# A change to a kernel

A Trainium2 kernel in Tile for eight cores. Each change is traced through the code before it is run; then its result is given, and at the end why.

## The inputs

From the reference program:

~~~python
kernel_name = 'mk_xattn_ffn_d1_seqx_r4_959b85'
~~~

The reference program's inputs, by name, type and shape, before any split over the cores:

~~~text
x: bfloat16 [4, 512, 256]
ctx_512: bfloat16 [4, 1024, 128]
L0_xattn_Wk: bfloat16 [256, 256]
L0_xattn_bk: bfloat16 [256]
L0_xattn_Wq: bfloat16 [256, 256]
L0_xattn_bq: bfloat16 [256]
L0_xattn_Wv: bfloat16 [256, 256]
L0_xattn_bv: bfloat16 [256]
L0_xattn_Wck: bfloat16 [128, 256]
L0_xattn_bck: bfloat16 [256]
L0_xattn_Wcq: bfloat16 [256, 256]
L0_xattn_bcq: bfloat16 [256]
L0_xattn_Wcv: bfloat16 [128, 256]
L0_xattn_bcv: bfloat16 [256]
L0_xattn_Wp: bfloat16 [256, 256]
L0_xattn_bp: bfloat16 [256]
L0_ffn_router_scale: bfloat16 [256]
L0_ffn_router_w: bfloat16 [256, 8]
L0_ffn_gating_w: bfloat16 [8, 2, 512, 256]
L0_ffn_linear_w: bfloat16 [8, 512, 256]
L0_ffn_per_expert_scale: bfloat16 [8]
~~~

## The kernel

This version passes the check below.

~~~python
from concourse import bass, mybir
from concourse.kernels.custom_comms.mesh import tile_mesh_allgather_device
F32 = mybir.dt.float32
BF = mybir.dt.bfloat16
HF = mybir.dt.float16
U32 = mybir.dt.uint32
AF = mybir.ActivationFunctionType
ALU = mybir.AluOpType
AX = mybir.AxisListType
GROUPS = [list(range(8))]
BIG = 65504.0
SHIFT_SELF = 2.0
SHIFT_CROSS = 6.0
def input_shard_spec():
    return {
        "x": (("core_a", "core_b"), None, None),
        "ctx_512": (("core_a", "core_b"), None, None),
        "L0_ffn_gating_w": (("core_a", "core_b", "hbm"), None, None, None),
    }
def bc(ap, dim, n):
    if not isinstance(ap, bass.AP):
        ap = ap[:]
    ap = ap.unsqueeze(dim)
    sh = list(ap.shape)
    sh[dim] = n
    return ap.broadcast_to(sh)
def kernel(tc, ins, outs):
    nc = tc.nc
    out = outs[0]
    PE, V, S, G = nc.tensor, nc.vector, nc.scalar, nc.gpsimd
    pid = nc.partition_id()
    r = pid % 2
    L = lambda n: ins["L0_xattn_" + n]
    FW = lambda n: ins["L0_ffn_" + n]
    with (
        tc.sbuf_pool(name="c", bufs=1) as c,
        tc.sbuf_pool(name="p", bufs=3) as pp,
        tc.psum_pool(name="ps", bufs=2) as psp,
        tc.psum_pool(name="pa", bufs=2) as pap,
        tc.psum_pool(name="pm", bufs=2) as pmp,
    ):
        def slot(dt=F32):
            return psp.tile([128, 2, 512 if dt == F32 else 1024], dt, name="s" + str(dt)[-2:], tag="s")
        def misc(dt=F32):
            return pmp.tile([128, 512 if dt == F32 else 1024], dt, name="m" + str(dt)[-2:], tag="m")
        x_sb = c.tile([128, 4, 256], BF, name="x_sb")
        xv = ins["x"][0].rearrange("(t p) d -> p t d", p=128)
        ctx_sb = c.tile([128, 8, 128], BF, name="ctx_sb")
        W = {}
        for nm in ("Wk", "Wq", "Wcq", "Wck", "Wv", "Wcv", "Wp"):
            W[nm] = c.tile([128, L(nm).shape[0] // 128, 256], BF, name=nm)
        vecs = c.tile([16, 128], BF, name="vecs")
        def ldw(eng, nm):
            eng.dma_start(out=W[nm][:], in_=L(nm).rearrange("(k p) n -> p k n", p=128))
        def ldv(eng, i, t):
            eng.dma_start(out=vecs[2 * i:2 * i + 2, :], in_=t.rearrange("(k p) -> k p", p=128))
        nc.sync.dma_start(out=x_sb[:, 0:2], in_=xv[:, 0:2])
        nc.scalar.dma_start(out=x_sb[:, 2:4], in_=xv[:, 2:4])
        ldv(G, 0, L("bq"))
        ldv(G, 1, L("bk"))
        ldv(G, 2, L("bcq"))
        ldv(G, 3, L("bck"))
        ldw(nc.sync, "Wq")
        ldw(nc.scalar, "Wk")
        nc.sync.dma_start(out=ctx_sb[:], in_=ins["ctx_512"][0].rearrange("(p t) d -> p t d", p=128))
        ldw(nc.scalar, "Wck")
        ldw(nc.sync, "Wcq")
        ldw(nc.sync, "Wv")
        ldw(nc.sync, "Wcv")
        ldv(nc.sync, 4, FW("router_scale"))
        ldv(nc.sync, 5, L("bv"))
        ldv(nc.sync, 6, L("bcv"))
        gw = c.tile([128, 8, 256], BF, name="gw")
        nc.sync.dma_start(out=gw[:], in_=FW("gating_w")[0].rearrange("g (b p) d -> p (g b) d", p=128))
        ldw(nc.sync, "Wp")
        xo = c.tile([128, 2, 256], BF, name="xo")
        xov = ins["x"][0].rearrange("(c p two) d -> two p c d", two=2, p=128)
        nc.sync.dma_start(out=xo[:], in_=xov[bass.ds(r, 1)].squeeze(0))
        bpb = c.tile([128, 256], BF, name="bpb")
        nc.sync.dma_start(out=bpb[:], in_=bc(L("bp"), 0, 128))
        pes = c.tile([128, 8], BF, name="pes")
        nc.sync.dma_start(out=pes[:], in_=bc(FW("per_expert_scale"), 0, 128))
        rw = c.tile([128, 2, 8], BF, name="rw")
        nc.sync.dma_start(out=rw[:], in_=FW("router_w").rearrange("(k p) e -> p k e", p=128))
        lw = c.tile([128, 8, 4, 256], BF, name="lw")
        for e in range(0, 8, 2):
            nc.sync.dma_start(out=lw[:, e:e + 2], in_=FW("linear_w")[e:e + 2].rearrange("e (b p) d -> p e b d", p=128))
        half = c.tile([128, 4], F32, name="half")
        G.memset(half[:], -0.5)
        idf = c.tile([128, 128], F32, name="idf")
        G.memset(idf[:], 1.0)
        G.affine_select(out=idf[:], in_=idf[:], pattern=[[-1, 128]], compare_op=ALU.is_equal, fill=0.0, base=0,
                        channel_multiplier=1)
        identh = c.tile([128, 128], HF, name="identh")
        G.tensor_copy(out=identh[:], in_=idf[:])
        ident = c.tile([128, 128], BF, name="ident")
        G.tensor_copy(out=ident[:], in_=idf[:])
        hm = c.tile([128, 8], F32, name="hm")
        V.tensor_reduce(out=hm[:], in_=idf[:].rearrange("p (h s) -> p h s", s=16), axis=AX.X, op=ALU.add)
        hmask = c.tile([128, 8], HF, name="hmask")
        V.tensor_copy(out=hmask[:], in_=hm[:])
        tri = c.tile([128, 128], F32, name="tri")
        G.memset(tri[:], BIG)
        G.affine_select(out=tri[:], in_=tri[:], pattern=[[1, 128]], compare_op=ALU.is_ge, fill=0.0, base=0,
                        channel_multiplier=-1)
        msk = c.tile([128, 64], HF, name="msk")
        G.tensor_copy(out=msk[:], in_=tri[:, bass.ds(r, 64, step=2)])
        psA = [c.tile([128, 4, 256], HF, name=f"psA{i}") for i in range(2)]
        psB = [c.tile([128, 2, 512], HF, name=f"psB{i}") for i in range(2)]
        for t in psA + psB:
            G.memset(t[:, :, 0:64], 0.0)
        va = c.tile([128, 4, 16, 17], HF, name="va")
        vca = c.tile([128, 8, 16, 17], HF, name="vca")
        G.memset(va[:, :, :, 16:17], 1.0)
        G.memset(vca[:, :, :, 16:17], 1.0)
        io8 = c.tile([128, 8], F32, name="io8")
        G.iota(io8[:], pattern=[[1, 8]], base=0, channel_multiplier=0, allow_small_or_imprecise_dtypes=True)
        def ln_stats(src_list, nm):
            n = len(src_list)
            st = c.tile([128, n, 6], F32, name=nm + "st")
            mv = c.tile([128, n, 2], F32, name=nm + "mv")
            rs = c.tile([128, n], F32, name=nm + "rs")
            ve = c.tile([128, n], F32, name=nm + "ve")
            for t in range(n):
                V.bn_stats(out=st[:, t], in_=src_list[t])
            for t in range(n):
                V.bn_aggr(out=mv[:, t], in_=st[:, t])
            V.tensor_scalar(out=ve[:], in0=mv[:, :, 1], scalar1=1e-5, scalar2=None, op0=ALU.add)
            G.tensor_tensor(out=rs[:], in0=ve[:], in1=half[:, 0:n], op=ALU.pow)
            return mv, rs
        mv1, rs1 = ln_stats([x_sb[:, t] for t in range(4)], "l1")
        xn = c.tile([128, 4, 256], HF, name="xn")
        xnT = c.tile([128, 2, 512], HF, name="xnT")
        for t in range(4):
            V.tensor_scalar(out=xn[:, t], in0=x_sb[:, t], scalar1=mv1[:, t, 0:1], scalar2=rs1[:, t:t + 1],
                            op0=ALU.subtract, op1=ALU.mult)
        for hf in range(2):
            xps = misc(HF)
            for t in range(2):
                for kc in range(2):
                    PE.transpose(xps[:, kc * 256 + t * 128:kc * 256 + t * 128 + 128],
                                 xn[:, 2 * hf + t, kc * 128:(kc + 1) * 128], identh[:])
            src = xps[:, 0:512].rearrange("p (k t) -> p k t", k=2)
            if hf == 0:
                V.tensor_copy(out=xnT[:, :, 0:256], in_=src)
            else:
                S.copy(out=xnT[:, :, 256:512], in_=src)
        vps = misc(BF)
        PE.transpose(vps[:, 0:8], vecs[0:8, :], ident[0:8, 0:8])
        vec = c.tile([128, 8], F32, name="vec")
        V.tensor_copy(out=vec[:], in_=vps[:, 0:8])
        qT = {"s": c.tile([128, 2, 256], HF, name="qTs"), "c": c.tile([128, 2, 256], HF, name="qTc")}
        qz = {"s": c.tile([128, 2, 8, 256], HF, name="qzs"), "c": c.tile([128, 2, 8, 256], HF, name="qzc")}
        kT = c.tile([128, 2, 512], HF, name="kT")
        kcT = c.tile([128, 2, 1024], HF, name="kcT")
        def proj_q(nm, wn, b0, ct, eng, meng):
            qp = misc()
            for kc in range(2):
                PE.matmul(qp[:, 0:256], lhsT=W[wn][:, kc, ct * 128:(ct + 1) * 128],
                          rhs=xnT[:, kc, bass.ds(r, 256, step=2)], start=kc == 0, stop=kc == 1)
            if eng is V:
                V.tensor_scalar(out=qT[nm][:, ct], in0=qp[:, 0:256], scalar1=vec[:, b0 + ct:b0 + ct + 1],
                                scalar2=None, op0=ALU.add)
            else:
                S.activation(out=qT[nm][:, ct], in_=qp[:, 0:256], func=AF.Identity, bias=vec[:, b0 + ct:b0 + ct + 1])
            for h in range(0, 8, 4):
                meng.tensor_tensor(out=qz[nm][:, ct, h:h + 4], in0=bc(qT[nm][:, ct], 1, 4),
                                   in1=bc(hmask[:, h:h + 4], 2, 256), op=ALU.mult)
        def proj_k(ct, eng):
            kp = misc()
            for kc in range(2):
                PE.matmul(kp[:], lhsT=W["Wk"][:, kc, ct * 128:(ct + 1) * 128], rhs=xnT[:, kc], start=kc == 0,
                          stop=kc == 1)
            if eng is V:
                V.tensor_scalar(out=kT[:, ct], in0=kp[:], scalar1=vec[:, 2 + ct:3 + ct], scalar2=None, op0=ALU.add)
            else:
                S.activation(out=kT[:, ct], in_=kp[:], func=AF.Identity, bias=vec[:, 2 + ct:3 + ct])
        proj_q("s", "Wq", 0, 0, V, V)
        proj_k(0, S)
        proj_q("s", "Wq", 0, 1, V, V)
        proj_k(1, S)
        def proj_v(t0):
            vp = misc()
            for t in range(2):
                for kc in range(2):
                    PE.matmul(vp[:, t * 256:(t + 1) * 256], lhsT=xnT[:, kc, (t0 + t) * 128:(t0 + t + 1) * 128],
                              rhs=W["Wv"][:, kc], start=(kc == 0 and t == 0), stop=kc == 1, skip_group_check=True)
            V.tensor_copy(out=va[:, t0:t0 + 2, :, 0:16], in_=vp[:].rearrange("p (t h d) -> p t h d", t=2, d=16))
        proj_v(0)
        proj_v(2)
        ctxT = c.tile([128, 1024], BF, name="ctxT")
        def bg_front():
            cps = misc(BF)
            for t in range(8):
                PE.transpose(cps[:, t * 128:(t + 1) * 128], ctx_sb[:, t], ident[:])
            V.tensor_copy(out=ctxT[:], in_=cps[:])
            yield
            proj_q("c", "Wcq", 4, 0, V, G)
            yield
            for ct in range(2):
                for hf in range(2):
                    kp = misc()
                    PE.matmul(kp[:], lhsT=W["Wck"][:, 0, ct * 128:(ct + 1) * 128],
                              rhs=ctxT[:, hf * 512:(hf + 1) * 512], start=True, stop=True)
                    V.tensor_scalar(out=kcT[:, ct, hf * 512:(hf + 1) * 512], in0=kp[:],
                                    scalar1=vec[:, 6 + ct:7 + ct], scalar2=None, op0=ALU.add)
                    yield
                if ct == 0:
                    proj_q("c", "Wcq", 4, 1, V, G)
                    yield
            for t in range(0, 8, 2):
                vp = misc()
                for j in range(2):
                    PE.matmul(vp[:, j * 256:(j + 1) * 256], lhsT=ctxT[:, (t + j) * 128:(t + j + 1) * 128],
                              rhs=W["Wcv"][:, 0], start=j == 0, stop=True, skip_group_check=True)
                V.tensor_copy(out=vca[:, t:t + 2, :, 0:16], in_=vp[:].rearrange("p (t h d) -> p t h d", t=2, d=16))
                yield
        gmine = c.tile([128, 2048], BF, name="gmine")
        gT = c.tile([128, 8, 2048], BF, name="gT")
        res = c.tile([128, 2, 256], F32, name="res")
        rws = c.tile([128, 2, 2, 8], BF, name="rws")
        def bg_w():
            for kc in range(2):
                gp = misc(BF)
                for b in range(8):
                    PE.transpose(gp[:, b * 128:b * 128 + 128], gw[:, b, kc * 128:(kc + 1) * 128], ident[:])
                V.tensor_copy(out=gmine[:, kc * 1024:(kc + 1) * 1024], in_=gp[:])
                yield
            tile_mesh_allgather_device(tc, gT[:], gmine[:], "R p f -> S p R f", replica_groups=GROUPS)
            vps = misc(BF)
            PE.transpose(vps[:, 0:16], vecs[0:16, :], ident[0:16, 0:16])
            vecb = c.tile([128, 6], BF, name="vecb")
            V.tensor_copy(out=vecb[:], in_=vps[:, 8:14])
            rwf = c.tile([128, 2, 8], F32, name="rwf")
            V.tensor_tensor(out=rwf[:], in0=rw[:], in1=bc(vecb[:, 0:2], 2, 8), op=ALU.mult)
            V.tensor_copy(out=rws[:, :, 0], in_=rwf[:])
            V.tensor_tensor(out=rws[:, :, 1], in0=rwf[:], in1=rws[:, :, 0], op=ALU.subtract)
            for ch in range(2):
                G.tensor_tensor(out=res[:, ch], in0=xo[:, ch], in1=bpb[:], op=ALU.add)
            yield
            rp = misc()
            for j in range(4):
                PE.matmul(rp[:, 0:256], lhsT=vecb[:, 2 + j:3 + j].broadcast_to([128, 128]), rhs=W["Wp"][:, j % 2],
                          start=j == 0, stop=j == 3)
            for ch in range(2):
                V.tensor_tensor(out=res[:, ch], in0=res[:, ch], in1=rp[:, 0:256], op=ALU.add)
            yield
        def score(dst, nm, kt, h, k0, q0, n):
            ct, hh = h // 8, h % 8
            PE.matmul(dst, lhsT=kt[:, ct, k0 * 128:(k0 + 1) * 128], rhs=qz[nm][:, ct, hh, q0:q0 + n], start=True,
                      stop=True, skip_group_check=True)
        class Acc:
            def __init__(self, vt):
                self.t = pap.tile([128, 16, 17], F32, name="av", tag="av")
                self.vt, self.first = vt, True
            def add(self, h, P, kb):
                PE.matmul(self.t[:, h, :], lhsT=P, rhs=self.vt[:, kb, h, :], start=self.first, stop=True,
                          skip_group_check=True)
                self.first = False
        def self_unit(ch, u, acc):
            per = 4 if ch == 0 else 2
            hs = list(range(u * per, (u + 1) * per))
            sp = slot()
            if ch == 0:
                pt = psA[u % 2]
                for i, h in enumerate(hs):
                    o = (i % 2) * 192
                    score(sp[:, i // 2, o:o + 64], "s", kT, h, 1, 64, 64)
                    score(sp[:, i // 2, o + 64:o + 192], "s", kT, h, 0, 0, 128)
                S.activation(out=pt[:, :, 64:256].rearrange("p (a b) c -> p a b c", a=2),
                             in_=sp[:, :, 0:384].rearrange("p a (b c) -> p a b c", b=2), func=AF.Exp, scale=0.25,
                             bias=-SHIFT_SELF)
                kbs = (1, 0)
            else:
                pt = psB[u % 2]
                for i, h in enumerate(hs):
                    score(sp[:, i, 0:64], "s", kT, h, 3, 192, 64)
                    score(sp[:, i, 64:192], "s", kT, h, 2, 128, 128)
                    score(sp[:, i, 192:320], "s", kT, h, 0, 128, 128)
                    score(sp[:, i, 320:448], "s", kT, h, 1, 128, 128)
                S.activation(out=pt[:, :, 64:512], in_=sp[:, :, 0:448], func=AF.Exp, scale=0.25, bias=-SHIFT_SELF)
                kbs = (3, 2, 0, 1)
            dv = pt[:, :, 64:192].rearrange("p h (a b) -> p h a b", a=2)
            V.tensor_tensor(out=dv, in0=dv, in1=bc(bc(msk[:], 1, 2), 1, len(hs)), op=ALU.min)
            return [(acc, h, pt[:, i, 128 * j:128 * j + 128], kb) for i, h in enumerate(hs)
                    for j, kb in enumerate(kbs)]
        def cross_unit(ch, h, acc):
            sp = slot()
            for kb in range(8):
                score(sp[:, kb // 4, (kb % 4) * 128:(kb % 4) * 128 + 128], "c", kcT, h, kb, ch * 128, 128)
            pt = pp.tile([128, 8, 128], HF, name="pc")
            S.activation(out=pt[:].rearrange("p (a b) c -> p a (b c)", a=2), in_=sp[:], func=AF.Exp, scale=0.25,
                         bias=-SHIFT_CROSS)
            return [(acc, h, pt[:, kb], kb) for kb in range(8)]
        pend = []
        def flush(jobs):
            for a, h, P, kb in pend:
                a.add(h, P, kb)
            pend[:] = jobs
        def normalize(acc, nm):
            rc = c.tile([128, 16], F32, name="rc" + nm)
            y = c.tile([128, 16, 16], F32, name="y" + nm)
            V.reciprocal(out=rc[:], in_=acc.t[:, :, 16])
            V.tensor_tensor(out=y[:], in0=acc.t[:, :, 0:16], in1=bc(rc[:], 2, 16), op=ALU.mult)
            return y
        x2 = c.tile([128, 2, 256], F32, name="x2")
        fT = c.tile([128, 2, 256], HF, name="fT")
        fL = c.tile([128, 2, 256], HF, name="fL")
        xs = c.tile([128, 8, 2, 256], HF, name="xs")
        fin = c.tile([128, 2, 256], BF, name="fin")
        def post(ch, ys, yc):
            n = str(ch)
            Q0 = ch * 128
            y = c.tile([128, 256], F32, name="y" + n)
            V.tensor_tensor(out=y[:], in0=ys[:].rearrange("p a b -> p (a b)"),
                            in1=yc[:].rearrange("p a b -> p (a b)"), op=ALU.add)
            yT = c.tile([128, 2, 256], BF, name="yT" + n)
            yp = misc()
            for kc in range(2):
                PE.transpose(yp[:, kc * 128:(kc + 1) * 128], y[:, kc * 128:(kc + 1) * 128], idf[:])
            V.tensor_copy(out=yT[:, 0], in_=yp[:, 0:256])
            V.tensor_tensor(out=yT[:, 1], in0=yp[:, 0:256], in1=yT[:, 0], op=ALU.subtract)
            yield
            op = misc()
            for j in range(4):
                PE.matmul(op[:, 0:256], lhsT=yT[:, j // 2, (j % 2) * 128:(j % 2) * 128 + 128], rhs=W["Wp"][:, j % 2],
                          start=j == 0, stop=j == 3)
            V.tensor_tensor(out=x2[:, ch], in0=op[:, 0:256], in1=res[:, ch], op=ALU.add)
            mv, rs = ln_stats([x2[:, ch]], "l2" + n)
            xf = c.tile([128, 256], F32, name="xf" + n)
            V.tensor_scalar(out=xf[:], in0=x2[:, ch], scalar1=mv[:, 0, 0:1], scalar2=rs[:, 0:1], op0=ALU.subtract,
                            op1=ALU.mult)
            yield
            fp = misc()
            for kc in range(2):
                PE.transpose(fp[:, kc * 128:kc * 128 + 128], xf[:, kc * 128:(kc + 1) * 128], idf[:])
            fpv = fp[:, 0:256].rearrange("p (a b) -> p a b", a=2)
            V.tensor_copy(out=fT[:, :, Q0:Q0 + 128], in_=fpv)
            V.tensor_tensor(out=fL[:, :, Q0:Q0 + 128], in0=fpv, in1=fT[:, :, Q0:Q0 + 128], op=ALU.subtract)
            yield
            lp = misc()
            for j in range(4):
                PE.matmul(lp[:, 0:16], lhsT=(fT, fL)[j // 2][:, j % 2, Q0:Q0 + 128],
                          rhs=rws[:, j % 2].rearrange("p a b -> p (a b)"), start=j == 0, stop=j == 3)
            lg2 = c.tile([128, 2, 8], F32, name="lg2" + n)
            lg = c.tile([128, 8], F32, name="lg" + n)
            V.tensor_copy(out=lg2[:], in_=lp[:, 0:16].rearrange("p (b e) -> p b e", b=2))
            V.tensor_tensor(out=lg[:], in0=lg2[:, 0], in1=lg2[:, 1], op=ALU.add)
            ms = c.tile([128, 2], F32, name="ms" + n)
            V.tensor_tensor(out=ms[:, 0:1], in0=rs[:], in1=rs[:], op=ALU.mult)
            V.tensor_tensor(out=ms[:, 0:1], in0=ms[:, 0:1], in1=mv[:, :, 1], op=ALU.mult)
            V.tensor_scalar(out=ms[:, 0:1], in0=ms[:, 0:1], scalar1=1e-6, scalar2=None, op0=ALU.add)
            G.tensor_tensor(out=ms[:, 1:2], in0=ms[:, 0:1], in1=half[:, 0:1], op=ALU.pow)
            mx = c.tile([128, 8], F32, name="mx" + n)
            mi = c.tile([128, 8], U32, name="mi" + n)
            mif = c.tile([128, 2], F32, name="mif" + n)
            V.max(out=mx[:], in_=lg[:])
            V.max_index(out=mi[:], in_max=mx[:], in_values=lg[:])
            V.tensor_copy(out=mif[:], in_=mi[:, 0:2])
            dd = c.tile([128, 1], F32, name="dd" + n)
            V.tensor_tensor(out=dd[:], in0=mx[:, 0:1], in1=mx[:, 1:2], op=ALU.subtract)
            V.tensor_tensor(out=dd[:], in0=dd[:], in1=ms[:, 1:2], op=ALU.mult)
            th = c.tile([128, 1], F32, name="th" + n)
            S.activation(out=th[:], in_=dd[:], func=AF.Tanh, scale=1.0 / 32.0)
            c2 = c.tile([128, 2], F32, name="c2" + n)
            V.tensor_scalar(out=c2[:, 0:1], in0=th[:], scalar1=0.5, scalar2=0.5, op0=ALU.mult, op1=ALU.add)
            V.tensor_scalar(out=c2[:, 1:2], in0=th[:], scalar1=-0.5, scalar2=0.5, op0=ALU.mult, op1=ALU.add)
            oh = c.tile([128, 2, 8], F32, name="oh" + n)
            for k in range(2):
                V.tensor_scalar(out=oh[:, k], in0=io8[:], scalar1=mif[:, k:k + 1], scalar2=c2[:, k:k + 1],
                                op0=ALU.is_equal, op1=ALU.mult)
            cwf = c.tile([128, 8], F32, name="cwf" + n)
            cw = c.tile([128, 8], BF, name="cw" + n)
            V.tensor_tensor(out=cwf[:], in0=oh[:, 0], in1=oh[:, 1], op=ALU.add)
            V.tensor_tensor(out=cw[:], in0=cwf[:], in1=pes[:], op=ALU.mult)
            yield
            for e0 in (0, 4):
                cb = misc()
                for e in range(4):
                    PE.matmul(cb[:, e * 128:e * 128 + 128], lhsT=cw[:, e0 + e:e0 + e + 1].broadcast_to([128, 128]),
                              rhs=ident[:], start=True, stop=True, skip_group_check=True)
                V.tensor_tensor(out=xs[:, e0:e0 + 4, :, Q0:Q0 + 128], in0=bc(fT[:, :, Q0:Q0 + 128], 1, 4),
                                in1=bc(cb[:].rearrange("p (e t) -> p e t", e=4), 2, 2), op=ALU.mult)
                yield
        def gate(dst, e, g, hb, ch, first):
            for kc in range(2):
                w0 = kc * 1024 + g * 512 + hb * 128
                PE.matmul(dst, lhsT=gT[:, e, w0:w0 + 128],
                          rhs=(fT[:, kc] if g == 0 else xs[:, e, kc])[:, ch * 128:(ch + 1) * 128],
                          start=(kc == 0 and first), stop=kc == 1, skip_group_check=True)
        GA = c.tile([128, 8, 2, 4, 128], BF, name="GA")
        def gates_bg(ch):
            for e in range(8):
                for g in range(2):
                    gp = misc()
                    for hb in range(4):
                        gate(gp[:, hb * 128:(hb + 1) * 128], e, g, hb, ch, hb == 0)
                    V.tensor_copy(out=GA[:, e, g], in_=gp[:].rearrange("p (a b) -> p a b", a=4))
                    yield
        def down(acc, at, e, last):
            for hb in range(4):
                PE.matmul(acc, lhsT=at[:, hb], rhs=lw[:, e, hb], start=(e == 0 and hb == 0), stop=(last and hb == 3),
                          skip_group_check=True)
        def finish(ch, acc):
            V.tensor_tensor(out=fin[:, ch], in0=acc, in1=x2[:, ch], op=ALU.add)
        def run(*gens):
            for g in gens:
                yield from g
        def step(g, n=1):
            for _ in range(n):
                next(g, None)
        bg = run(bg_front(), bg_w())
        aS = [Acc(va), None]
        for u in range(4):
            flush(self_unit(0, u, aS[0]))
            step(bg, 2)
        aS[1] = Acc(va)
        for u in range(8):
            flush(self_unit(1, u, aS[1]))
            if u == 0:
                ys0 = normalize(aS[0], "s0")
            step(bg, 1)
        for _ in bg:
            pass
        aC = [Acc(vca), None]
        for h in range(16):
            flush(cross_unit(0, h, aC[0]))
            if h == 0:
                ys1 = normalize(aS[1], "s1")
        aC[1] = Acc(vca)
        bg = None
        for h in range(16):
            flush(cross_unit(1, h, aC[1]))
            if h == 0:
                yc0 = normalize(aC[0], "c0")
                bg = run(post(0, ys0, yc0), gates_bg(0))
            else:
                step(bg, 2)
        flush([])
        for _ in bg:
            pass
        yc1 = normalize(aC[1], "c1")
        pB = post(1, ys1, yc1)
        oA = pap.tile([128, 256], F32, name="oA", tag="av")
        at = c.tile([128, 8, 4, 128], BF, name="at")
        gel = c.tile([128, 8, 4, 128], BF, name="gel")
        for e in range(0, 8, 2):
            step(pB, 1)
            S.activation(out=gel[:, e:e + 2], in_=GA[:, e:e + 2, 0], func=AF.Gelu_apprx_tanh)
            V.tensor_tensor(out=at[:, e:e + 2], in0=GA[:, e:e + 2, 1], in1=gel[:, e:e + 2], op=ALU.mult)
            for j in range(2):
                down(oA[:], at[:, e + j], e + j, e + j == 7)
        finish(0, oA[:])
        for _ in pB:
            pass
        oB = pap.tile([128, 256], F32, name="oB", tag="av")
        prev = None
        for e in range(8):
            gp = slot()
            for g in range(2):
                for hb in range(4):
                    gate(gp[:, g, hb * 128:(hb + 1) * 128], e, g, hb, 1, hb == 0)
            ge = pp.tile([128, 512], BF, name="ge")
            S.activation(out=ge[:], in_=gp[:, 0], func=AF.Gelu_apprx_tanh)
            a2 = pp.tile([128, 4, 128], BF, name="a2")
            V.tensor_tensor(out=a2[:].rearrange("p a b -> p (a b)"), in0=gp[:, 1], in1=ge[:], op=ALU.mult)
            if prev is not None:
                down(oB[:], prev, e - 1, False)
            prev = a2
        down(oB[:], prev, 7, True)
        finish(1, oB[:])
        every = c.tile([128, 8, 512], BF, name="every")
        tile_mesh_allgather_device(tc, every[:], fin[:].rearrange("p a b -> p (a b)"), "R p f -> S p R f",
                                   replica_groups=GROUPS)
        ov = out.rearrange("b (c p two) d -> p b two c d", two=2, p=128)
        for b in range(4):
            for two in range(2):
                nc.sync.dma_start(out=ov[:, b, two], in_=every[:, 2 * b + two].rearrange("p (c d) -> p c d", c=2))
~~~

## The check

Each version is built for the chip and then run in the instruction-level simulator with its race detector on. The run must end, and the outputs must be finite and agree with the reference within bounds. A version can fail by a data race, a semaphore race, a deadlock, NaN or inf, wrong values, a read of memory that it has not written, or a refusal by the build. The simulator fills memory that was never written with NaN and refuses most reads of bytes that still belong to an earlier tile. Tile gives a tile its slot at its first write; tiles of one tag take their slots in the order in which the code first writes them, while other ready work may be reordered; a deadlock over slots is found when the kernel is built.

## Change 1, to the kernel above

~~~diff
--- before.py
+++ after.py
@@ -34,10 +34,11 @@
     FW = lambda n: ins["L0_ffn_" + n]
     with (
         tc.sbuf_pool(name="c", bufs=1) as c,
-        tc.sbuf_pool(name="p", bufs=3) as pp,
-        tc.psum_pool(name="ps", bufs=2) as psp,
-        tc.psum_pool(name="pa", bufs=2) as pap,
-        tc.psum_pool(name="pm", bufs=2) as pmp,
+        tc.sbuf_pool(name="p", bufs=4) as pp,
+        tc.psum_pool(name="ps", bufs=3) as psp,
+        tc.psum_pool(name="pa", bufs=1) as pap,
+        tc.psum_pool(name="pm", bufs=1) as pmp,
+        tc.manual_schedule(engines={mybir.EngineType.PE, mybir.EngineType.Activation}),
     ):
         def slot(dt=F32):
             return psp.tile([128, 2, 512 if dt == F32 else 1024], dt, name="s" + str(dt)[-2:], tag="s")
@@ -56,14 +57,14 @@
             eng.dma_start(out=vecs[2 * i:2 * i + 2, :], in_=t.rearrange("(k p) -> k p", p=128))
         nc.sync.dma_start(out=x_sb[:, 0:2], in_=xv[:, 0:2])
         nc.scalar.dma_start(out=x_sb[:, 2:4], in_=xv[:, 2:4])
-        ldv(G, 0, L("bq"))
-        ldv(G, 1, L("bk"))
-        ldv(G, 2, L("bcq"))
-        ldv(G, 3, L("bck"))
+        nc.sync.dma_start(out=ctx_sb[:], in_=ins["ctx_512"][0].rearrange("(p t) d -> p t d", p=128))
+        ldv(nc.scalar, 0, L("bq"))
+        ldv(nc.scalar, 1, L("bk"))
+        ldv(nc.sync, 2, L("bcq"))
+        ldv(nc.sync, 3, L("bck"))
+        ldw(nc.scalar, "Wck")
         ldw(nc.sync, "Wq")
-        ldw(nc.scalar, "Wk")
-        nc.sync.dma_start(out=ctx_sb[:], in_=ins["ctx_512"][0].rearrange("(p t) d -> p t d", p=128))
-        ldw(nc.scalar, "Wck")
+        ldw(nc.sync, "Wk")
         ldw(nc.sync, "Wcq")
         ldw(nc.sync, "Wv")
         ldw(nc.sync, "Wcv")
@@ -91,30 +92,30 @@
         G.memset(idf[:], 1.0)
         G.affine_select(out=idf[:], in_=idf[:], pattern=[[-1, 128]], compare_op=ALU.is_equal, fill=0.0, base=0,
                         channel_multiplier=1)
-        identh = c.tile([128, 128], HF, name="identh")
-        G.tensor_copy(out=identh[:], in_=idf[:])
         ident = c.tile([128, 128], BF, name="ident")
         G.tensor_copy(out=ident[:], in_=idf[:])
-        hm = c.tile([128, 8], F32, name="hm")
-        V.tensor_reduce(out=hm[:], in_=idf[:].rearrange("p (h s) -> p h s", s=16), axis=AX.X, op=ALU.add)
-        hmask = c.tile([128, 8], HF, name="hmask")
-        V.tensor_copy(out=hmask[:], in_=hm[:])
-        tri = c.tile([128, 128], F32, name="tri")
-        G.memset(tri[:], BIG)
-        G.affine_select(out=tri[:], in_=tri[:], pattern=[[1, 128]], compare_op=ALU.is_ge, fill=0.0, base=0,
-                        channel_multiplier=-1)
+        identh = c.tile([128, 128], HF, name="identh")
+        pmask = c.tile([128, 2], F32, name="pmask")
         msk = c.tile([128, 64], HF, name="msk")
-        G.tensor_copy(out=msk[:], in_=tri[:, bass.ds(r, 64, step=2)])
-        psA = [c.tile([128, 4, 256], HF, name=f"psA{i}") for i in range(2)]
-        psB = [c.tile([128, 2, 512], HF, name=f"psB{i}") for i in range(2)]
-        for t in psA + psB:
-            G.memset(t[:, :, 0:64], 0.0)
+        psA = [c.tile([128, 4, 256], HF, name=f"psA{i}") for i in range(4)]
+        psB = [c.tile([128, 2, 512], HF, name=f"psB{i}") for i in range(4)]
         va = c.tile([128, 4, 16, 17], HF, name="va")
         vca = c.tile([128, 8, 16, 17], HF, name="vca")
-        G.memset(va[:, :, :, 16:17], 1.0)
-        G.memset(vca[:, :, :, 16:17], 1.0)
         io8 = c.tile([128, 8], F32, name="io8")
-        G.iota(io8[:], pattern=[[1, 8]], base=0, channel_multiplier=0, allow_small_or_imprecise_dtypes=True)
+        def late_consts():
+            G.tensor_copy(out=identh[:], in_=idf[:])
+            tri = c.tile([128, 128], F32, name="tri")
+            G.memset(tri[:], BIG)
+            G.affine_select(out=tri[:], in_=tri[:], pattern=[[1, 128]], compare_op=ALU.is_ge, fill=0.0, base=0,
+                            channel_multiplier=-1)
+            G.tensor_copy(out=msk[:], in_=tri[:, bass.ds(r, 64, step=2)])
+            G.memset(va[:, :, :, 16:17], 1.0)
+            for t in psA:
+                G.memset(t[:, :, 0:64], 0.0)
+            G.memset(vca[:, :, :, 16:17], 1.0)
+            for t in psB:
+                G.memset(t[:, :, 0:64], 0.0)
+            G.iota(io8[:], pattern=[[1, 8]], base=0, channel_multiplier=0, allow_small_or_imprecise_dtypes=True)
         def ln_stats(src_list, nm):
             n = len(src_list)
             st = c.tile([128, n, 6], F32, name=nm + "st")
@@ -129,56 +130,68 @@
             G.tensor_tensor(out=rs[:], in0=ve[:], in1=half[:, 0:n], op=ALU.pow)
             return mv, rs
         mv1, rs1 = ln_stats([x_sb[:, t] for t in range(4)], "l1")
+        late_consts()
+        for par in range(2):
+            V.tensor_reduce(out=pmask[:, par:par + 1],
+                            in_=idf[:].rearrange("p (j two s) -> p two j s", two=2, s=16)[:, par], axis=AX.XY,
+                            op=ALU.add)
+        vps = misc(BF)
+        PE.transpose(vps[:, 0:8], vecs[0:8, :], ident[0:8, 0:8])
+        vec = c.tile([128, 8], F32, name="vec")
+        V.tensor_copy(out=vec[:], in_=vps[:, 0:8])
+        cps = pap.tile([128, 1024], BF, name="cps", tag="av")
+        for t in range(8):
+            PE.transpose(cps[:, t * 128:(t + 1) * 128], ctx_sb[:, t], ident[:])
+        ctxT = c.tile([128, 1024], BF, name="ctxT")
+        S.copy(out=ctxT[:], in_=cps[:])
+        qz = {"s": c.tile([128, 2, 2, 256], HF, name="qzs"), "c": c.tile([128, 2, 2, 256], HF, name="qzc")}
+        kT = c.tile([128, 2, 512], HF, name="kT")
+        kcT = c.tile([128, 2, 1024], HF, name="kcT")
+        kp0 = slot()
+        for hf in range(2):
+            PE.matmul(kp0[:, hf], lhsT=W["Wck"][:, 0, 0:128], rhs=ctxT[:, hf * 512:(hf + 1) * 512], start=True,
+                      stop=True)
+        S.activation(out=kcT[:, 0].rearrange("p (a b) -> p a b", a=2), in_=kp0[:], func=AF.Identity,
+                     bias=vec[:, 6:7])
         xn = c.tile([128, 4, 256], HF, name="xn")
         xnT = c.tile([128, 2, 512], HF, name="xnT")
         for t in range(4):
             V.tensor_scalar(out=xn[:, t], in0=x_sb[:, t], scalar1=mv1[:, t, 0:1], scalar2=rs1[:, t:t + 1],
                             op0=ALU.subtract, op1=ALU.mult)
+        xps = slot(HF)
         for hf in range(2):
-            xps = misc(HF)
             for t in range(2):
                 for kc in range(2):
-                    PE.transpose(xps[:, kc * 256 + t * 128:kc * 256 + t * 128 + 128],
+                    PE.transpose(xps[:, hf, kc * 256 + t * 128:kc * 256 + t * 128 + 128],
                                  xn[:, 2 * hf + t, kc * 128:(kc + 1) * 128], identh[:])
-            src = xps[:, 0:512].rearrange("p (k t) -> p k t", k=2)
+            src = xps[:, hf, 0:512].rearrange("p (k t) -> p k t", k=2)
             if hf == 0:
                 V.tensor_copy(out=xnT[:, :, 0:256], in_=src)
             else:
                 S.copy(out=xnT[:, :, 256:512], in_=src)
-        vps = misc(BF)
-        PE.transpose(vps[:, 0:8], vecs[0:8, :], ident[0:8, 0:8])
-        vec = c.tile([128, 8], F32, name="vec")
-        V.tensor_copy(out=vec[:], in_=vps[:, 0:8])
-        qT = {"s": c.tile([128, 2, 256], HF, name="qTs"), "c": c.tile([128, 2, 256], HF, name="qTc")}
-        qz = {"s": c.tile([128, 2, 8, 256], HF, name="qzs"), "c": c.tile([128, 2, 8, 256], HF, name="qzc")}
-        kT = c.tile([128, 2, 512], HF, name="kT")
-        kcT = c.tile([128, 2, 1024], HF, name="kcT")
-        def proj_q(nm, wn, b0, ct, eng, meng):
-            qp = misc()
+        def mm_q(dst, wn, ct):
             for kc in range(2):
-                PE.matmul(qp[:, 0:256], lhsT=W[wn][:, kc, ct * 128:(ct + 1) * 128],
-                          rhs=xnT[:, kc, bass.ds(r, 256, step=2)], start=kc == 0, stop=kc == 1)
-            if eng is V:
-                V.tensor_scalar(out=qT[nm][:, ct], in0=qp[:, 0:256], scalar1=vec[:, b0 + ct:b0 + ct + 1],
-                                scalar2=None, op0=ALU.add)
+                PE.matmul(dst, lhsT=W[wn][:, kc, ct * 128:(ct + 1) * 128], rhs=xnT[:, kc, bass.ds(r, 256, step=2)],
+                          start=kc == 0, stop=kc == 1, skip_group_check=True)
+        def ev_q(nm, src, b0, ct):
+            for par in range(2):
+                V.tensor_scalar(out=qz[nm][:, par, ct], in0=src, scalar1=vec[:, b0 + ct:b0 + ct + 1],
+                                scalar2=pmask[:, par:par + 1], op0=ALU.add, op1=ALU.mult)
+        def mm_k(dst, ct):
+            for kc in range(2):
+                PE.matmul(dst, lhsT=W["Wk"][:, kc, ct * 128:(ct + 1) * 128], rhs=xnT[:, kc], start=kc == 0,
+                          stop=kc == 1)
+        qps = slot()
+        kps = slot()
+        for ct in range(2):
+            mm_q(qps[:, ct, 0:256], "Wq", ct)
+            ev_q("s", qps[:, ct, 0:256], 0, ct)
+            mm_k(kps[:, ct], ct)
+            if ct == 0:
+                S.activation(out=kT[:, ct], in_=kps[:, ct], func=AF.Identity, bias=vec[:, 2 + ct:3 + ct])
             else:
-                S.activation(out=qT[nm][:, ct], in_=qp[:, 0:256], func=AF.Identity, bias=vec[:, b0 + ct:b0 + ct + 1])
-            for h in range(0, 8, 4):
-                meng.tensor_tensor(out=qz[nm][:, ct, h:h + 4], in0=bc(qT[nm][:, ct], 1, 4),
-                                   in1=bc(hmask[:, h:h + 4], 2, 256), op=ALU.mult)
-        def proj_k(ct, eng):
-            kp = misc()
-            for kc in range(2):
-                PE.matmul(kp[:], lhsT=W["Wk"][:, kc, ct * 128:(ct + 1) * 128], rhs=xnT[:, kc], start=kc == 0,
-                          stop=kc == 1)
-            if eng is V:
-                V.tensor_scalar(out=kT[:, ct], in0=kp[:], scalar1=vec[:, 2 + ct:3 + ct], scalar2=None, op0=ALU.add)
-            else:
-                S.activation(out=kT[:, ct], in_=kp[:], func=AF.Identity, bias=vec[:, 2 + ct:3 + ct])
-        proj_q("s", "Wq", 0, 0, V, V)
-        proj_k(0, S)
-        proj_q("s", "Wq", 0, 1, V, V)
-        proj_k(1, S)
+                V.tensor_scalar(out=kT[:, ct], in0=kps[:, ct], scalar1=vec[:, 2 + ct:3 + ct], scalar2=None,
+                                op0=ALU.add)
         def proj_v(t0):
             vp = misc()
             for t in range(2):
@@ -186,28 +199,17 @@
                     PE.matmul(vp[:, t * 256:(t + 1) * 256], lhsT=xnT[:, kc, (t0 + t) * 128:(t0 + t + 1) * 128],
                               rhs=W["Wv"][:, kc], start=(kc == 0 and t == 0), stop=kc == 1, skip_group_check=True)
             V.tensor_copy(out=va[:, t0:t0 + 2, :, 0:16], in_=vp[:].rearrange("p (t h d) -> p t h d", t=2, d=16))
-        proj_v(0)
-        proj_v(2)
-        ctxT = c.tile([128, 1024], BF, name="ctxT")
         def bg_front():
-            cps = misc(BF)
-            for t in range(8):
-                PE.transpose(cps[:, t * 128:(t + 1) * 128], ctx_sb[:, t], ident[:])
-            V.tensor_copy(out=ctxT[:], in_=cps[:])
-            yield
-            proj_q("c", "Wcq", 4, 0, V, G)
-            yield
-            for ct in range(2):
-                for hf in range(2):
-                    kp = misc()
-                    PE.matmul(kp[:], lhsT=W["Wck"][:, 0, ct * 128:(ct + 1) * 128],
-                              rhs=ctxT[:, hf * 512:(hf + 1) * 512], start=True, stop=True)
-                    V.tensor_scalar(out=kcT[:, ct, hf * 512:(hf + 1) * 512], in0=kp[:],
-                                    scalar1=vec[:, 6 + ct:7 + ct], scalar2=None, op0=ALU.add)
-                    yield
-                if ct == 0:
-                    proj_q("c", "Wcq", 4, 1, V, G)
-                    yield
+            proj_v(0)
+            yield
+            qp = misc()
+            mm_q(qp[:, 0:256], "Wcq", 0)
+            ev_q("c", qp[:, 0:256], 4, 0)
+            yield
+            qp = misc()
+            mm_q(qp[:, 0:256], "Wcq", 1)
+            ev_q("c", qp[:, 0:256], 4, 1)
+            yield
             for t in range(0, 8, 2):
                 vp = misc()
                 for j in range(2):
@@ -215,6 +217,16 @@
                               rhs=W["Wcv"][:, 0], start=j == 0, stop=True, skip_group_check=True)
                 V.tensor_copy(out=vca[:, t:t + 2, :, 0:16], in_=vp[:].rearrange("p (t h d) -> p t h d", t=2, d=16))
                 yield
+            for hf in range(2):
+                kp = misc()
+                PE.matmul(kp[:], lhsT=W["Wck"][:, 0, 128:256], rhs=ctxT[:, hf * 512:(hf + 1) * 512], start=True,
+                          stop=True)
+                V.tensor_scalar(out=kcT[:, 1, hf * 512:(hf + 1) * 512], in0=kp[:], scalar1=vec[:, 7:8],
+                                scalar2=None, op0=ALU.add)
+                yield
+        def bg_late():
+            proj_v(2)
+            yield
         gmine = c.tile([128, 2048], BF, name="gmine")
         gT = c.tile([128, 8, 2048], BF, name="gT")
         res = c.tile([128, 2, 256], F32, name="res")
@@ -246,57 +258,71 @@
                 V.tensor_tensor(out=res[:, ch], in0=res[:, ch], in1=rp[:, 0:256], op=ALU.add)
             yield
         def score(dst, nm, kt, h, k0, q0, n):
-            ct, hh = h // 8, h % 8
-            PE.matmul(dst, lhsT=kt[:, ct, k0 * 128:(k0 + 1) * 128], rhs=qz[nm][:, ct, hh, q0:q0 + n], start=True,
-                      stop=True, skip_group_check=True)
+            ct, jj, par = h // 8, (h % 8) // 2, h % 2
+            PE.matmul(dst, lhsT=kt[32 * jj:32 * jj + 32, ct, k0 * 128:(k0 + 1) * 128],
+                      rhs=qz[nm][32 * jj:32 * jj + 32, par, ct, q0:q0 + n], start=True, stop=True,
+                      skip_group_check=True, tile_position=(32 * jj, 0))
         class Acc:
             def __init__(self, vt):
                 self.t = pap.tile([128, 16, 17], F32, name="av", tag="av")
                 self.vt, self.first = vt, True
-            def add(self, h, P, kb):
-                PE.matmul(self.t[:, h, :], lhsT=P, rhs=self.vt[:, kb, h, :], start=self.first, stop=True,
-                          skip_group_check=True)
-                self.first = False
-        def self_unit(ch, u, acc):
-            per = 4 if ch == 0 else 2
-            hs = list(range(u * per, (u + 1) * per))
-            sp = slot()
-            if ch == 0:
-                pt = psA[u % 2]
-                for i, h in enumerate(hs):
-                    o = (i % 2) * 192
-                    score(sp[:, i // 2, o:o + 64], "s", kT, h, 1, 64, 64)
-                    score(sp[:, i // 2, o + 64:o + 192], "s", kT, h, 0, 0, 128)
-                S.activation(out=pt[:, :, 64:256].rearrange("p (a b) c -> p a b c", a=2),
-                             in_=sp[:, :, 0:384].rearrange("p a (b c) -> p a b c", b=2), func=AF.Exp, scale=0.25,
-                             bias=-SHIFT_SELF)
-                kbs = (1, 0)
-            else:
-                pt = psB[u % 2]
-                for i, h in enumerate(hs):
-                    score(sp[:, i, 0:64], "s", kT, h, 3, 192, 64)
-                    score(sp[:, i, 64:192], "s", kT, h, 2, 128, 128)
-                    score(sp[:, i, 192:320], "s", kT, h, 0, 128, 128)
-                    score(sp[:, i, 320:448], "s", kT, h, 1, 128, 128)
-                S.activation(out=pt[:, :, 64:512], in_=sp[:, :, 0:448], func=AF.Exp, scale=0.25, bias=-SHIFT_SELF)
-                kbs = (3, 2, 0, 1)
+            def run(self, jobs):
+                for h, P, kb in jobs:
+                    PE.matmul(self.t[:, h, :], lhsT=P, rhs=self.vt[:, kb, h, :], start=self.first, stop=True,
+                              skip_group_check=True)
+                    self.first = False
+        def hd(ct, jj, par):
+            return 8 * ct + 2 * jj + par
+        def do_exp(o, i, shift):
+            S.activation(out=o, in_=i, func=AF.Exp, scale=0.25, bias=-shift)
+        def domask(pt, n):
             dv = pt[:, :, 64:192].rearrange("p h (a b) -> p h a b", a=2)
-            V.tensor_tensor(out=dv, in0=dv, in1=bc(bc(msk[:], 1, 2), 1, len(hs)), op=ALU.min)
-            return [(acc, h, pt[:, i, 128 * j:128 * j + 128], kb) for i, h in enumerate(hs)
-                    for j, kb in enumerate(kbs)]
-        def cross_unit(ch, h, acc):
-            sp = slot()
-            for kb in range(8):
-                score(sp[:, kb // 4, (kb % 4) * 128:(kb % 4) * 128 + 128], "c", kcT, h, kb, ch * 128, 128)
-            pt = pp.tile([128, 8, 128], HF, name="pc")
-            S.activation(out=pt[:].rearrange("p (a b) c -> p a (b c)", a=2), in_=sp[:], func=AF.Exp, scale=0.25,
-                         bias=-SHIFT_CROSS)
-            return [(acc, h, pt[:, kb], kb) for kb in range(8)]
-        pend = []
-        def flush(jobs):
-            for a, h, P, kb in pend:
-                a.add(h, P, kb)
-            pend[:] = jobs
+            V.tensor_tensor(out=dv, in0=dv, in1=bc(bc(msk[:], 1, 2), 1, n), op=ALU.min)
+        def pair_selfA(ct):
+            sl = [slot(), slot()]
+            for part in range(2):
+                for par in range(2):
+                    for jj in range(4):
+                        h, o = hd(ct, jj, par), par * 192
+                        d = sl[jj // 2][:, jj % 2]
+                        if part == 0:
+                            score(d[:, o + 64:o + 192], "s", kT, h, 0, 0, 128)
+                        else:
+                            score(d[:, o:o + 64], "s", kT, h, 1, 64, 64)
+            res = []
+            for u in range(2):
+                pt = psA[2 * ct + u]
+                do_exp(pt[:, :, 64:256].rearrange("p (a b) c -> p a b c", a=2),
+                       sl[u][:, :, 0:384].rearrange("p a (b c) -> p a b c", b=2), SHIFT_SELF)
+                domask(pt, 4)
+                res.append([(hd(ct, 2 * u + i // 2, i % 2), pt[:, i, 128 * j:128 * j + 128], 1 - j)
+                            for i in range(4) for j in range(2)])
+            return res
+        def pair_selfB(ct, par):
+            sl = [slot(), slot()]
+            for o, n, kb, q0 in ((64, 128, 2, 128), (192, 128, 0, 128), (320, 128, 1, 128), (0, 64, 3, 192)):
+                for jj in range(4):
+                    score(sl[jj // 2][:, jj % 2, o:o + n], "s", kT, hd(ct, jj, par), kb, q0, n)
+            res = []
+            for u in range(2):
+                pt = psB[2 * par + u]
+                do_exp(pt[:, :, 64:512], sl[u][:, :, 0:448], SHIFT_SELF)
+                domask(pt, 2)
+                res.append([(hd(ct, 2 * u + i, par), pt[:, i, 128 * j:128 * j + 128], kb)
+                            for i in range(2) for j, kb in enumerate((3, 2, 0, 1))])
+            return res
+        def pair_cross(ch, ct, par, kh):
+            sl = [slot(), slot()]
+            for k in range(4):
+                for jj in range(4):
+                    score(sl[jj // 2][:, jj % 2, k * 128:(k + 1) * 128], "c", kcT, hd(ct, jj, par), kh * 4 + k,
+                          ch * 128, 128)
+            res = []
+            for u in range(2):
+                pt = pp.tile([128, 2, 4, 128], HF, name="pc")
+                do_exp(pt[:].rearrange("p a b c -> p a (b c)"), sl[u][:], SHIFT_CROSS)
+                res.append([(hd(ct, 2 * u + i, par), pt[:, i, k], kh * 4 + k) for i in range(2) for k in range(4)])
+            return res
         def normalize(acc, nm):
             rc = c.tile([128, 16], F32, name="rc" + nm)
             y = c.tile([128, 16, 16], F32, name="y" + nm)
@@ -390,13 +416,14 @@
                           start=(kc == 0 and first), stop=kc == 1, skip_group_check=True)
         GA = c.tile([128, 8, 2, 4, 128], BF, name="GA")
         def gates_bg(ch):
+            gb = pmp.tile([128, 2, 2, 128], F32, name="gb", tag="m")
             for e in range(8):
                 for g in range(2):
-                    gp = misc()
-                    for hb in range(4):
-                        gate(gp[:, hb * 128:(hb + 1) * 128], e, g, hb, ch, hb == 0)
-                    V.tensor_copy(out=GA[:, e, g], in_=gp[:].rearrange("p (a b) -> p a b", a=4))
-                    yield
+                    for hp in range(2):
+                        for b in range(2):
+                            gate(gb[:, hp, b], e, g, 2 * hp + b, ch, b == 0)
+                        V.tensor_copy(out=GA[:, e, g, 2 * hp:2 * hp + 2], in_=gb[:, hp])
+                        yield "g"
         def down(acc, at, e, last):
             for hb in range(4):
                 PE.matmul(acc, lhsT=at[:, hb], rhs=lw[:, e, hb], start=(e == 0 and hb == 0), stop=(last and hb == 3),
@@ -406,54 +433,59 @@
         def run(*gens):
             for g in gens:
                 yield from g
-        def step(g, n=1):
-            for _ in range(n):
-                next(g, None)
-        bg = run(bg_front(), bg_w())
-        aS = [Acc(va), None]
-        for u in range(4):
-            flush(self_unit(0, u, aS[0]))
-            step(bg, 2)
-        aS[1] = Acc(va)
-        for u in range(8):
-            flush(self_unit(1, u, aS[1]))
-            if u == 0:
-                ys0 = normalize(aS[0], "s0")
-            step(bg, 1)
-        for _ in bg:
+        def step(n=1):
+            while n > 0:
+                n -= 1 if next(bg[0], "end") == "g" else 2
+        pairs = []
+        for ch in range(2):
+            if ch == 0:
+                pairs += [("s0", lambda ct=ct: pair_selfA(ct)) for ct in range(2)]
+            else:
+                pairs += [("s1", lambda ct=ct, par=par: pair_selfB(ct, par)) for ct in range(2) for par in range(2)]
+            pairs += [("c%d" % ch, lambda ch=ch, ct=ct, par=par, kh=kh: pair_cross(ch, ct, par, kh))
+                      for ct in range(2) for par in range(2) for kh in range(2)]
+        bg = [run(bg_front(), bg_w(), bg_late())]
+        prev, acc, cur, ys = None, None, None, {}
+        step(4)
+        def retire(p, n):
+            nonlocal acc, cur
+            key, js = p
+            if key != cur:
+                if cur is not None:
+                    ys[cur] = normalize(acc, cur)
+                    if cur == "c0":
+                        for _ in bg[0]:
+                            pass
+                        bg[0] = run(post(0, ys["s0"], ys["c0"]), gates_bg(0))
+                acc, cur = Acc(va if key[0] == "s" else vca), key
+            acc.run(js[0])
+            step(n)
+            acc.run(js[1])
+            step(n)
+        for key, fn in pairs:
+            js = fn()
+            if prev is not None:
+                retire(prev, 2)
+            prev = (key, js)
+        retire(prev, 2)
+        for _ in bg[0]:
             pass
-        aC = [Acc(vca), None]
-        for h in range(16):
-            flush(cross_unit(0, h, aC[0]))
-            if h == 0:
-                ys1 = normalize(aS[1], "s1")
-        aC[1] = Acc(vca)
-        bg = None
-        for h in range(16):
-            flush(cross_unit(1, h, aC[1]))
-            if h == 0:
-                yc0 = normalize(aC[0], "c0")
-                bg = run(post(0, ys0, yc0), gates_bg(0))
-            else:
-                step(bg, 2)
-        flush([])
-        for _ in bg:
-            pass
-        yc1 = normalize(aC[1], "c1")
-        pB = post(1, ys1, yc1)
+        ys["c1"] = normalize(acc, "c1")
+        pB = post(1, ys["s1"], ys["c1"])
         oA = pap.tile([128, 256], F32, name="oA", tag="av")
         at = c.tile([128, 8, 4, 128], BF, name="at")
         gel = c.tile([128, 8, 4, 128], BF, name="gel")
         for e in range(0, 8, 2):
-            step(pB, 1)
             S.activation(out=gel[:, e:e + 2], in_=GA[:, e:e + 2, 0], func=AF.Gelu_apprx_tanh)
             V.tensor_tensor(out=at[:, e:e + 2], in0=GA[:, e:e + 2, 1], in1=gel[:, e:e + 2], op=ALU.mult)
+        for e in range(0, 8, 2):
+            next(pB, None)
             for j in range(2):
                 down(oA[:], at[:, e + j], e + j, e + j == 7)
         finish(0, oA[:])
         for _ in pB:
             pass
-        oB = pap.tile([128, 256], F32, name="oB", tag="av")
+        oB = slot()[:, 0, 0:256]
         prev = None
         for e in range(8):
             gp = slot()
@@ -465,10 +497,10 @@
             a2 = pp.tile([128, 4, 128], BF, name="a2")
             V.tensor_tensor(out=a2[:].rearrange("p a b -> p (a b)"), in0=gp[:, 1], in1=ge[:], op=ALU.mult)
             if prev is not None:
-                down(oB[:], prev, e - 1, False)
+                down(oB, prev, e - 1, False)
             prev = a2
-        down(oB[:], prev, 7, True)
-        finish(1, oB[:])
+        down(oB, prev, 7, True)
+        finish(1, oB)
         every = c.tile([128, 8, 512], BF, name="every")
         tile_mesh_allgather_device(tc, every[:], fin[:].rearrange("p a b -> p (a b)"), "R p f -> S p R f",
                                    replica_groups=GROUPS)
~~~

### Trace

1. Hunks in order.
- Pools: `pp` goes to 4, `psp` to 3, `pap` to 1 and `pmp` to 1. PE and Activation go under `manual_schedule`.
- DMA: the vector loads and `Wk` move to other queues.
- Constants: most move into `late_consts()`. `hmask` becomes `pmask`. `psA` and `psB` become four tiles each.
- Front: `cps` takes tag "av"; `kp0`, `xps`, `qps` and `kps` take tag "s". `qz` becomes [128, par, ct, 256].
- Background: `bg_front` is reordered and `proj_v(2)` goes to `bg_late`.
- Attention: `score` becomes a K=32 row tile. `pair_selfA`, `pair_selfB` and `pair_cross` replace the units.
- Gates: one held tile `gb` under tag "m".
- Driver: `pairs`, `retire` and `step`. At the end `oB` comes from tag "s".

2. PSUM space. An "s" tile is 2 × 2048 B, so 3 × 2 = 6 banks. "av" holds `cps`, 1024 × 2 = 2048 B, or the accumulator, 16 × 17 × 4 = 1088 B: 1 bank. "m" is 1 bank, and `gb` is 2 × 2 × 128 × 4 = 2048 B. The sum is 8 of 8 banks. SBUF: each `qz` falls from 8 KiB to 2 KiB and the `qT` pair goes, while `psA` and `psB` add 8 KiB and `pp` adds 4 KiB. It shrinks.

3. Does `pmask` select the right head? `"p (j two s) -> p two j s"` at `par` keeps columns 32j + 16·par + s of the identity. The sum over 4 × 16 is 1 exactly where bit 4 of the partition equals `par`. Head h of a ct half sits at partitions 16·(h%8) = 32·jj + 16·par. `score` multiplies rows 32jj to 32jj+31 with the other half of `qz` zero. `ev_q` adds the bias and then masks, so bias does not leak into the other head. Its two pointer scalars, `vec` and `pmask`, are both F32; the Trainium skill's VectorE page requires two in one instruction to have the same dtype.

4. Do row tiles meet in a bank? The Trainium skill's PSUM page says different row tiles must not write one bank at the same time. `sl[jj // 2][:, jj % 2]` gives jj 0, 1, 2, 3 four different banks, since each second index is one 2 KiB bank. All writes of one pair into one bank come from one row tile. A later pair may put jj=2 where jj=0 wrote, but that tile gets its slot only after the `do_exp` read of the old one. The operands start at partitions 32jj and `tile_position=(32 * jj, 0)` matches; the output starts at partition 0.

5. Column maps. selfA: par=1, jj=3, ct=0 is h=7, o=192: columns 256:384 hold kb 0, and 192:256 hold kb 1. The exp puts it in `psA[1]` at i=3, and the job list names `hd(0, 2+1, 1)` = 7 with kb `1 - j`. The zero columns 0:64 pad kb 1. selfB: 0:64 is kb 3, then 2, 0, 1, matching `(3, 2, 0, 1)`. Cross: 4 × 128 columns fill a bank, kb = kh·4 + k. The maps agree.

6. Is anything read before the code writes it? Background items: 1 `proj_v(0)`; 2 and 3 cross q; 4–7 `vca`; 8–9 `kcT` ct 1; 10–13 `bg_w`; 14 `proj_v(2)`. `step(4)` runs 1 and 2. Retiring P0 runs 3 and 4, P1 runs 5 and 6, P2 runs 7 and 8, P3 runs 9 and 10.
P2 scores need `qz["c"]` ct 0 (item 2) and `kcT[:, 0]` (`kp0`). Retiring P2 multiplies kb 0–3: items 4 and 5 are done. Retiring P3 multiplies kb 4–7: items 6 and 7 are done, 7 falling between P2's two halves. P6 is the first ct 1 cross pair; items 3, 8 and 9 are done. Item 14 falls in retiring P5, far ahead of P10, the first that reads `va` kb 2 and 3. `identh`, `msk`, the zero pads and the ones columns are written by `late_consts()`, called before all users.

7. Switches of `cur`. Retiring P2 calls `normalize(acc, "s0")`, then makes the new accumulator. Retiring P10 normalizes c0, drains `bg[0]`, and builds `post(0, ys["s0"], ys["c0"])` with both keys present. From P10 to P21 there are 24 calls of `step(2)`, 48 units. Post takes 6 × 2 = 12 and gates 32, so 44. The later drain covers any remainder; "end" subtracts 2, so `step` ends.

8. Can the single slots deadlock under fixed PE and ACT order? "av": `cps` is read by `S.copy` before the first accumulator; each accumulator is last read by `normalize` before the next first write; `oA` comes after c1's. "m": every `misc()` tile is finished before its generator yields. `gb` lives across yields, but `gates_bg` runs after `post(0)` and is drained before `pB`, so no other "m" tile is written in between. "s": pair k needs two slots, and the exp that frees an older one stands earlier in ACT order.
"pc": four buffers hold pair k and pair k+1, since pair k−1 has been retired by then. Program order satisfies every wait.

9. `oB` and the "s" slots. It is first written at e=1, after gp0 and gp1: three slots in use. gp2 waits for gp0's readers, `S.activation` and `V.tensor_tensor`, which precede it in code. gp4 needs a slot while `oB` keeps one until `finish(1, oB)`. With strict rotation it would wait on `oB` for ever; slots come from a free pool, so gp2's freed slot serves. That closes it.

10. Accumulation bits. In `gb`, `gate(..., b == 0)` starts at b=0, kc=0 and clears the bank; b=1 finds its bits clear and overwrites, then adds. The next hp's start clears bits only, not data, and V's copy of the other half is ordered with PE because both touch one bank of one tensor. The accumulator starts once, and each head's first matmul overwrites; all kb of both kh then add.

11. Reuse of `psB[2 * par + u]`: ct=1, par=0 writes it after (0,0)'s matmuls were issued in retiring P10, while P12's exp comes later; tracked as write-after-read. `psA` is used once per tile. `res = []` is local, so `post` still sees the outer `res` tile.

12. `vecs[0:16]` is transposed with rows 14 and 15 never loaded; the diff leaves that line, and only columns 8:14 are taken. The bodies of `manual_schedule` and the allgather are not shown; nothing printed puts them in conflict.

13. Weighing. No fault followed to an end. The riskiest new access is the row-tiled `score` write, closed by `sl[jj // 2][:, jj % 2]`; next is the held `oB`, closed by free-pool allocation. The forecast is that the version will pass.

Verdict before the run: it passes the check (chance of passing: 81 in 100).

### Result

The version passed the check.

## Why change 1 passed

A near version read memory that it had not written, or went out of bounds:

~~~text
concourse.bass_interp.WorkerFailure: Worker process crashed during simulation: 1 (exit code 1), 3 (exit code 1), 4 (exit code 1), 5 (exit code 1), 6 (exit code 1), 7 (exit code 1)
Worker 1 raised RuntimeError: Attempt to read data for sbuf tensor va_178 (id: 36) accessed memory that's partially uninitialized
(The other workers' errors are in this exception's `raised`, and on stderr.)
~~~

From that version to this one:

~~~diff
--- before.py
+++ after.py
@@ -447,4 +447,5 @@
         bg = [run(bg_front(), bg_w(), bg_late())]
         prev, acc, cur, ys = None, None, None, {}
+        step(4)
         def retire(p, n):
             nonlocal acc, cur
~~~

The place most easily broken is the hand-placed background work. Before the change, `proj_v(0)` and `proj_v(2)` stood in straight-line code ahead of all attention. Now `proj_v(0)` is the first item of `bg_front`, and it runs only when `step` reaches it.

`step(4)` before the loop subtracts 2 for each item that does not yield "g", so it runs `proj_v(0)` and the cross q projection of ct 0. Only then does the first `retire` call `acc.run(js[0])`, whose eight matmuls take `self.vt[:, kb, h, :]` for heads 0 to 3 and kb 1 and 0.

Without that line, `retire` runs `js[0]` before its first `step(n)`. At that point only `G.memset(va[:, :, :, 16:17], 1.0)` has written `va`: 1 element of each 17. This matches "partially uninitialized" on `va_178`. The message names no instruction, so the first such matmul is the likely reader.

Rule, from the code and the message: a read placed before its write in the code has no write to wait for. The same two-item lead also has `vca` kb 2 and 3 written before the first cross `js[0]`; without it that read would be early too (not run).

On a chip. No chip run of this version is shown, and a pass in the simulator leaves that open.

The trace in hindsight. The forecast was right. Step 6 decided it: it ran the items against the pairs and began with "`step(4)` runs 1 and 2". It left out the most exposed reader, the first pair's `js[0]` on `va` kb 0 and 1, and step 13 ranked the row-tiled write as riskiest instead. Recounted: 22 pairs, 14 background items, 48 units against 44, 8 PSUM banks. The result settles for the checker the held `oB` in step 9, the row tiles in step 4 and the unloaded `vecs` rows in step 12. Step 12 left the body of `manual_schedule` open; it was not printed.

To carry over. When straight-line producers move into a generator stepped between consumers, count the items finished before the first consumer call, and check every buffer it reads, including ones partly filled by a memset.
